# Causal attention layer with output projection and FP6 block-quantised feed-forward

A Trainium2 kernel in raw Bass, and a series of changes to it. Each change is traced through the code, then its result is given.

The kernel computes one layer: projections of x, causal attention over sixteen heads in groups of four, an output projection with bias and residual, and a feed-forward product on block-quantised operands. Python placement code assigns every piece of work to a slot when the kernel is built, and each engine then runs its own program over the same slots, ordered against the others by semaphores only. Scores rotate over three PSUM banks, one bank accumulates probabilities times values, and four ring banks serve, in the order of `USES`, the row-maximum units and all other matrix work. `emptied` makes tensor wait until the use `RING` places earlier has been read by vector or scalar. Scalar takes exponentials and copies, vector reduces and normalises, gpsimd masks and splits, and sync moves data through DRAM scratch.

## The inputs

The reference program's inputs, by name, type and shape:

~~~text
L0_attn_x: float32 [4, 2048, 256]
L0_attn_Wq: float32 [256, 256]
L0_attn_Wk: float32 [256, 256]
L0_attn_Wv: float32 [256, 256]
L0_attn_Wo: float32 [256, 256]
L0_attn_bo: float32 [256]
L0_ffn_weight: float32 [256, 256]
L0_ffn_bias: float32 [256]
~~~

## The kernel

This version passes the check below. Parts that the changes do not touch are left out, as marked.

~~~python
import concourse.bass as bass
from concourse import mybir
from contextlib import ExitStack
F32 = mybir.dt.float32
BF16 = mybir.dt.bfloat16
I32 = mybir.dt.int32
ALU = mybir.AluOpType
ACT = mybir.ActivationFunctionType
AX = mybir.AxisListType
P = 128
B, C, E = 4, 2048, 256
H, D = 16, 16
HG = 4
NG = B * H // HG
CHUNK = 512
NCH = B * C // CHUNK
TILES = CHUNK // P
QC = C // CHUNK
KB = C // P
EH = E // P
LEVELS = 3
ROWS = 6 * D
VW = D + 1
SCALE = 1.0 / float(E) ** 0.5
EPS = 1e-5
MASKED = -1e38
BLOCK = 32
FP6_MAX = 7.5
MIN_SCALE = 1e-30
ROUND = 1.5 * 2.0 ** 20
EXPONENT = 0x7F800000
def key_blocks(qc):
    diagonal, full = [TILES * qc + j for j in range(TILES)], list(range(TILES * qc))
    mixed = []
    for kb in diagonal:
        mixed += [kb] + full[:1]
        full = full[1:]
    return mixed + full
NK = NG * QC
QCS = [k % QC for k in range(NK)]
SIZES = [TILES * (qc + 1) for qc in QCS]
FIRSTS = [sum(SIZES[:k]) for k in range(NK)]
STEPS = [(k, kb) for k in range(NK) for kb in key_blocks(QCS[k])]
NS = len(STEPS)
DIAGONAL = [s for s, (k, kb) in enumerate(STEPS) if kb >= TILES * QCS[k]]
DIAGONAL_NO = {s: n for n, s in enumerate(DIAGONAL)}
GROUP_STEPS = NS // NG
NPROBS = 4
UNITS, UNIT_STEPS = [], []
# ... lines 50 to 56 left out
UNITS_DONE = [sum(1 for u in UNITS if u[0] <= k) for k in range(NK)]
def unit_width(n):
    k, t, c, first, heads = UNITS[n]
    return CHUNK if c < QCS[k] else (t % TILES + 1) * P
PRO = 19
MAX_LEAD = 21
SLOTS = range(-PRO, NS + 200)
def max_steps_until(p):
    if p < 0:
        return max(0, min(4, 2 * (p + PRO - 10))) + max(0, min(8, 2 * (p + PRO - 13)))
    if p < 7:
        return 12 + (p + 1) * 12 // 7
    if p < 20:
        return 24 + (p - 6) * 17 // 13
    return min(NS, p + MAX_LEAD)
UNITS_AT = {p: [n for m in range(max_steps_until(p - 1) if p > -PRO else 0, max_steps_until(p))
                for n in UNIT_STEPS[m]] for p in SLOTS}
MAX_DONE = [min(p for p in SLOTS if max_steps_until(p) >= FIRSTS[k] + SIZES[k]) for k in range(NK)]
AT, FILLED = {}, {}
def at(kind, p):
    return AT.get((kind, p), [])
def room(engine, p):
    busy = 0 <= p < NS
    if engine == "items":
        return 2.0 if busy else 5.0
    if engine == "vector":
        return 0.9 if busy else 6.0
    return (1.6 if p - 1 in DIAGONAL_NO else 2.3) if busy else 6.0
def spend(engine, p, cost):
    FILLED[engine, p] = FILLED.get((engine, p), 0) + cost
def put(engine, p, cost, kind, *which):
    while FILLED.get((engine, p), 0) > 0 and FILLED[engine, p] + cost > room(engine, p):
        p += 1
    spend(engine, p, cost)
    AT.setdefault((kind, p), []).append(which)
    return p
def item(p, cost, *what):
    return put("items", p, cost, *what)
def vector(p, cost, *what):
    return put("vector", p, cost, *what)
def pool(p, cost, *what):
    return put("pool", p, cost, *what)
def sync(p, kind, *which):
    AT.setdefault((kind, p), []).append(which)
def early(n):
    return n < QC
def late(n):
    return n >= NCH - QC
def place_project(n, start):
    quick = early(n)
    gap = 0 if quick else 1
    sync(start, "load_x", n)
    p = vector(start + 1, 0.85, "stats", n, 0)
    p = vector(p, 0.85, "stats", n, 1)
    p = vector(p, 0.65, "moments", n)
    p = pool(p + gap, 0.6, "deviation", n)
    for a in range(2):
        p = (vector(p, 1.1, "quick_normal", n, a) if quick else pool(p, 1.2, "normal", n, a))
    p += 1
    for e in range(EH):
        p = item(p, 0.45, "turn_x", n, e)
    p += 2
    lows = []
    for m, j in ((0, None), (1, 0), (2, None), (3, 1)):
        p = item(max(p, lows[m - 2] if m > 1 else p), 1.75, "project", n, m)
        r = 4 * n + m
        if quick:
            q = vector(p, 1.1, "quick_split", r)
            q = pool(q, 1.8, "split_low", r)
        else:
            q = pool(p + 2, 1.7, "split", r)
            q = pool(q, 1.7, "split_low", r)
        lows.append(q)
        sync(q + 1, "store_qk", r)
        if j is not None:
            p = item(p + gap, 1.75, "project_v", n, j)
        p += gap
    sync(max(p, q) + 1, "store_v", n)
    return max(p, q) + 1
def place_output(n, start):
    quick = late(n)
    gap = 0 if quick else 1
    sync(start, "load_out", n)
    p = start + 2
    for e in range(EH):
        p = item(p, 0.45, "turn_ctx", n, e)
    p += 2 - quick
    for a in range(2):
        p = item(p, 1.95, "attend", n, a)
        spend("vector", p + 1, 0.7)
    p = vector(p + 1, 0.85, "stats2", n, 0)
    p = vector(p, 0.85, "stats2", n, 1)
    p = vector(p, 0.65, "moments2", n)
    p = pool(p + gap, 0.6, "deviation2", n)
    for a in range(2):
        p = (vector(p, 0.85, "quick_normal2", n, a) if quick else pool(p, 1.2, "normal2", n, a))
    for a in range(2):
        p = vector(p + gap * (1 - a), 0.65, "block_max", n, a)
    p = vector(p, 0.6, "scale", n)
    for a in range(2):
        p = (vector(p, 0.6, "quick_divide", n, a) if quick else pool(p + gap * (1 - a), 1.3, "divide", n, a))
    p = vector(p + gap, 0.75, "exponent", n)
    p = vector(p, 0.75, "shift_high", n)
    p = vector(p, 0.75, "shift_low", n)
    q = p
    for a in range(2):
        q = pool(q + gap * (1 - a), 1.35, "odd", n, a)
        q = pool(q, 1.35, "odd_back", n, a)
    for a in range(2):
        if quick:
            p = vector(p, 0.6, "quick_even", n, a)
            p = vector(p, 0.6, "quick_even_back", n, a)
        else:
            q = pool(q, 1.35, "even", n, a)
            q = pool(q, 1.35, "even_back", n, a)
    p = max(p, q)
    for a in range(2):
        p = vector(p + gap * (1 - a), 0.6, "grid", n, a)
    for a in range(2):
        p = pool(p + gap * (1 - a), 1.3, "dequantise", n, a)
    p += 1
    for e in range(EH):
        p = item(p, 0.45, "turn_xd", n, e)
    p += 2 - quick
    for a in range(2):
        p = item(p, 1.95, "feed", n, a)
        spend("vector", p + 1, 0.7)
    sync(p + 2, "store_out", n)
    return p + 2
for k in range(NK):
    p = vector(MAX_DONE[k], 0.3, "maximum", k)
    p = pool(p + 1, 0.9, "split_max", k)
    p = item(p + 1, 0.15, "turn_max", k)
    sync(p + 1, "load_max", k)
    assert p + 3 <= FIRSTS[k] or k < 1, (k, p, FIRSTS[k])
    done_at = FIRSTS[k] + SIZES[k] + 1
    p = item(done_at + 1, 0.45, "turn_acc", k)
    spend("vector", p + 1, 0.7)
    sync(p + 2, "store_ctx", k)
PROJECTED = {}
for n in range(QC):
    PROJECTED[n] = place_project(n, -PRO + 3 * n)
OUT_AT, DONE_AT = {}, {}
for b in range(B):
    if b + 1 < B:
        for c in range(QC):
            n = QC * (b + 1) + c
            PROJECTED[n] = place_project(n, 160 * b + 4 + 30 * c)
            assert PROJECTED[n] + 3 < 160 * b + 138 + 6 * c, (n, PROJECTED[n])
    for c in range(QC):
        n = QC * b + c
        k = (QC * (b + 1) - 1) * QC + c
        ready = FIRSTS[k] + SIZES[k] + 6
        free = DONE_AT[n - 1 if n <= NCH - QC else n - 2] + 1 if n else 0
        if late(n) and c == 1:
            free = OUT_AT[n - 1] + 4
        OUT_AT[n] = max(ready, free)
        DONE_AT[n] = place_output(n, OUT_AT[n])
for g in range(NG):
    for c in range(QC):
        p = max(GROUP_STEPS * (g - 1) + 2 + 3 * c, -PRO)
        n = QC * (g // QC) + c
        p = max(p, PROJECTED[n] + 1)
        sync(p, "load_rows", g, c)
        sync(max(p, GROUP_STEPS * (g - 1) + 5 + 3 * c), "load_values", g, c)
vector(-PRO + 4, 3.0, "weights", 0)
vector(-PRO + 6, 3.0, "weights", 1)
item(-PRO + 10, 0.5, "turn_weights")
SLOTS = range(-PRO, max(p for kind, p in AT) + 3)
SCORE_BANKS, ACC_BANK, RING_BANKS = [0, 1, 2], 3, [4, 5, 6, 7]
RING = len(RING_BANKS)
ITEM_KINDS = ("turn_max", "turn_acc", "turn_x", "project", "project_v", "turn_weights", "turn_ctx", "attend", "turn_xd",
              "feed")
BY_SCALAR = ("turn_x", "project", "project_v", "turn_max", "turn_ctx", "turn_xd")
def share(things, slot, slots):
    return things[slot * len(things) // slots:(slot + 1) * len(things) // slots]
USES = []
UNIT_USE, ITEM_USE, ITEM_NO = {}, {}, {}
n_scalar = n_vector = 0
for p in SLOTS:
    for n in UNITS_AT.get(p, []):
        UNIT_USE[n] = len(USES)
        USES.append(("unit", n + 1))
    for kind in ITEM_KINDS:
        for which in at(kind, p):
            what = (kind, *which)
            ITEM_USE[what] = len(USES)
            if kind in BY_SCALAR:
                n_scalar += 1
# ... lines 246 to 251 left out
def out_set(n):
    return n % 2 if late(n) else 0
def before_in_set(n):
    same = [m for m in range(n) if out_set(m) == out_set(n)]
    return (same[-1] if same else None), len(same)
def layer_kernel(nc, x, wq, wk, wv, wo, bo, wf, bf, out):
    qk_scratch = nc.dram_tensor("qk_scratch", [2, LEVELS, E, B * C], BF16, kind="Internal").ap()
    v_scratch = nc.dram_tensor("v_scratch", [B, QC, H // HG, P, TILES * HG * VW], F32, kind="Internal").ap()
    ctx_scratch = nc.dram_tensor("ctx_scratch", [B, QC, H // HG, P, TILES * HG * D], F32, kind="Internal").ap()
    x_dram = x.rearrange("b (n j p) e -> (b n) p j e", p=P, j=TILES)
    out_dram = out.rearrange("b (n j p) e -> (b n) p j e", p=P, j=TILES)
    with ExitStack() as stack:
        def sbuf(name, shape, dt=F32):
            return stack.enter_context(nc.sbuf_tensor(name, [P] + shape, dt))
        def sem(name):
            return stack.enter_context(nc.semaphore(name))
        ident = sbuf("ident", [P])
        identb = sbuf("identb", [P], BF16)
        maskb = sbuf("maskb", [P], BF16)
        zerob = sbuf("zerob", [CHUNK], BF16)
        onesb = sbuf("onesb", [P], BF16)
        half_power = sbuf("half_power", [TILES])
        w_q = sbuf("w_q", [EH, E])
        w_k = sbuf("w_k", [EH, E])
        w_v = sbuf("w_v", [EH, E])
        w_o = sbuf("w_o", [EH, E])
        w_f = sbuf("w_f", [EH, E])
        w_fT = sbuf("w_fT", [EH, E])
        bias_in = [sbuf(f"bias_in{i}", [E]) for i in range(2)]
        bias_part = sbuf("bias_part", [LEVELS, E], BF16)
        bias_sum = sbuf("bias_sum", [E])
        bias_rows = [sbuf(f"bias_rows{i}", [E], BF16) for i in range(2)]
        k_rows = [sbuf(f"k_rows{u}", [HG, C], BF16) for u in range(2)]
        q_rows = [sbuf(f"q_rows{u}", [QC, HG, CHUNK], BF16) for u in range(2)]
        v_in = [sbuf(f"v_in{u}", [KB, HG * VW]) for u in range(2)]
        probs = [sbuf(f"probs{u}", [HG, CHUNK]) for u in range(NPROBS)]
        acc_sb = sbuf("acc_sb", [CHUNK])
        max_parts = [sbuf(f"max_parts{u}", [HG, TILES, QC]) for u in range(2)]
        neg_rest = [sbuf(f"neg_rest{u}", [HG * TILES]) for u in range(2)]
        neg_max = [sbuf(f"neg_max{u}", [LEVELS, HG * TILES], BF16) for u in range(2)]
# ... lines 292 to 301 left out
        def view(w, n):
            a = taken[0]
            taken[0] += n
            return shop[w][:, a:a + n]
# ... lines 306 to 319 left out
        NB = TILES * E // BLOCK
        HALF = TILES * E // 2
# ... lines 322 to 327 left out
        psum = stack.enter_context(nc.psum_tensor("psum", [P, 8, CHUNK], F32))
        bank = [psum[:, i, :] for i in range(8)]
        acc_bank = bank[ACC_BANK]
        def ring_bank(use):
            return bank[RING_BANKS[use % RING]]
        consts_ready = sem("consts_ready")
# ... lines 334 to 381 left out
        NW = 5
        N_WEIGHTS = NW * 16 + 2 * LEVELS * 16
        def wait(eng, semaphore, value):
            if value > 0:
                eng.wait_ge(semaphore, value)
        def emptied(eng, use):
            if use >= RING:
                by, count = USES[use - RING]
                if by == "unit":
                    eng.wait_ge(unit_used, count)
                elif by == "scalar":
                    eng.wait_ge(scalar_emptied, count)
                else:
                    eng.wait_ge(vector_emptied, count)
        K_STACK = ((0, 3, 0, 1), (3, 2, 0, 1), (5, 1, 0, 1))
        Q_STACK = ((0, 3, 0, 0), (3, 2, 1, 0), (5, 1, 2, 0))
        @block.sync
        def _(sp):
# ... lines 400 to 405 left out
            def load_x(n):
                v = n % 2
                if n >= 2:
                    sp.wait_ge(for_scalar, ITEM_NO["turn_x", n - 2, EH - 1])
                sp.dma_start(x_in[v], x_dram[n]).then_inc(x_loaded[v], 16)
            def store_qk(r):
                n, m = divmod(r, 4)
                sp.wait_ge(low_ready, r + 1)
                sp.dma_start(qk_scratch[m // 2, :, (m % 2) * P:(m % 2 + 1) * P, n * CHUNK:(n + 1) * CHUNK]
                             .rearrange("l p n -> p l n"), parts[r % 2]).then_inc(qk_stored[r % 2], 16)
            def store_v(n):
                v = n % 2
                sp.wait_ge(scalar_emptied, ITEM_NO["project_v", n, 1])
                sp.dma_start(v_scratch[n // QC, n % QC].rearrange("g p n -> p g n"),
                             v_out[v].rearrange("p g j h d -> p g (j h d)")).then_inc(v_stored[v], 16)
            def load_rows(g, c):
# ... lines 422 to 427 left out
                for which, rows, stack_ in ((0, q_rows, Q_STACK), (1, k_rows, K_STACK)):
                    for first, count, part, step in stack_:
                        for r in range(count):
                            src = qk_scratch[which, part + step * r, head_row:head_row + HG * D, tokens:tokens + CHUNK]
                            dst = rows[u][(first + r) * D:(first + r + 1) * D]
                            dst = dst[:, :, c * CHUNK:(c + 1) * CHUNK] if which else dst[:, c, :, :]
                            sp.dma_start(dst, src.rearrange("(h r) n -> r h n", h=HG)).then_inc(kq_loaded[u][c], 16)
            def load_values(g, c):
                u, n = g % 2, QC * (g // QC) + c
# ... lines 437 to 455 left out
            def load_out(n):
# ... lines 457 to 463 left out
                elif w == 1:
                    for u in range(2):
                        sp.wait_ge(qk_stored[u], 16 * 2 * NCH)
                        sp.wait_ge(v_stored[u], 16 * NCH // 2)
                for g in range(H // HG):
                    sp.dma_start(ctx_in[w][:, :, g * HG * D:(g + 1) * HG * D],
                                 ctx_scratch[b, c, g].rearrange("p (j n) -> p j n", j=TILES)
                                 ).then_inc(ctx_loaded[w], 16)
                wait(sp, y_stored[w], 16 * times)
                sp.dma_start(x_mid[w], x_dram[n]).then_inc(x_again[w], 16)
            def store_out(n):
                w = out_set(n)
                sp.wait_ge(vector_emptied, ITEM_NO["feed", n, 1])
                sp.dma_start(out_dram[n], x_mid[w]).then_inc(y_stored[w], 16)
# ... lines 478 to 491 left out
                    load_rows(g, c)
                for g, c in at("load_values", p):
                    load_values(g, c)
                for n, in at("store_out", p):
                    store_out(n)
                for n, in at("load_out", p):
                    load_out(n)
            for w in range(2):
                sp.wait_ge(y_stored[w], 16 * sum(1 for n in range(NCH) if out_set(n) == w))
        @block.gpsimd
        def _(pool):
            nc.gpsimd.memset(ident[:, :], 0.0)
            nc.gpsimd.memset(maskb[:, :], 0.0)
            nc.gpsimd.memset(half_power[:, :], -0.5)
            nc.gpsimd.memset(identb[:, :], 0.0).then_inc(const_step, 1)
            pool.wait_ge(const_step, 1)
            for m in (ident, identb):
                nc.gpsimd.affine_select(out=m[:, :], in_=m[:, :], compare_op=ALU.not_equal, fill=1.0, base=0,
                                        pattern=[[-1, P]], channel_multiplier=1)
            nc.gpsimd.affine_select(out=maskb[:, :], in_=maskb[:, :], compare_op=ALU.is_ge, fill=MASKED, base=0,
                                    pattern=[[-1, P]], channel_multiplier=1).then_inc(consts_ready, 1)
            pool.wait_ge(consts_ready, 1)
            links = [0]
            def link(instruction):
                links[0] += 1
                instruction.then_inc(pool_chain, 1)
                pool.wait_ge(pool_chain, links[0])
            def mask(s):
                k, kb = STEPS[s]
                j = kb - TILES * QCS[k]
                pool.wait_ge(probs_ready, (s + 1) * HG)
                tri = probs[s % NPROBS][:, :, j * P:(j + 1) * P]
                nc.gpsimd.affine_select(out=tri, in_=tri, compare_op=ALU.is_ge, fill=0.0, base=0,
                                        pattern=[[0, HG], [1, P]], channel_multiplier=-1).then_inc(probs_masked, 1)
            def inverse_deviation(inv, mom):
                link(nc.gpsimd.tensor_scalar(inv, mom, EPS, 1.0, ALU.add, ALU.mult))
                return nc.gpsimd.tensor_tensor(out=inv, in0=inv, in1=half_power[:, :], op=ALU.pow)
            def deviation(n):
                pool.wait_ge(moments_ready, n + 1)
                wait(pool, xn_ready, 2 * n)
                inverse_deviation(inv_dev[:, :], moments[:, :, 1]).then_inc(deviation_ready, 1)
            def normal(n, a):
# ... lines 534 to 538 left out
            def split(r):
                v = r % 2
                pool.wait_ge(scalar_emptied, ITEM_NO["project", r // 4, r % 4])
                wait(pool, qk_stored[v], 16 * (r // 2))
                link(nc.gpsimd.tensor_copy(parts[v][:, 0, :], proj[v]))
                nc.gpsimd.tensor_tensor(out=proj[v], in0=proj[v], in1=parts[v][:, 0, :], op=ALU.subtract
# ... lines 545 to 580 left out
            def blocks(t, a):
                return t[:, a * HALF:(a + 1) * HALF].rearrange("p (a b) -> p a b", b=BLOCK)
            def per_block(s, a):
                return s[:, a * NB // 2:(a + 1) * NB // 2, None].broadcast_to([P, NB // 2, BLOCK])
# ... lines 585 to 589 left out
            def half(t, a):
                return t[:, a * HALF:(a + 1) * HALF]
# ... lines 592 to 599 left out
            def odd_back(n, a):
                w = out_set(n)
                nc.gpsimd.tensor_tensor(out=half(odd_sum[w], a), in0=half(odd_sum[w], a), in1=half(shift_hi[w], a),
                                        op=ALU.subtract).then_inc(odd_ready, 1)
# ... lines 604 to 611 left out
            def even_back(n, a):
                w = out_set(n)
                nc.gpsimd.tensor_tensor(out=half(grid[w], a), in0=half(grid[w], a), in1=half(shift_lo[w], a),
                                        op=ALU.subtract).then_inc(even_ready, 1)
# ... lines 616 to 620 left out
            for u in range(2):
                nc.gpsimd.memset(k_rows[u][ROWS:ROWS + LEVELS, :, :], 1.0).then_inc(rows_of_ones, 1)
                pool.wait_ge(rows_of_ones, u + 1)
            for p in SLOTS:
# ... lines 625 to 650 left out
                for n, a in at("dequantise", p):
                    dequantise(n, a)
        @block.scalar
        def _(act):
            act.wait_ge(zeros_ready, 1)
            def probabilities(s, h):
                k, kb = STEPS[s]
                a = max(kb - TILES * QCS[k], 0) * P
                n = s * HG + h
                if h == 0:
                    wait(act, values_done, s - NPROBS + 1)
                act.wait_ge(scores_ready, n + 1)
                nc.scalar.activation(probs[s % NPROBS][:, h, a:CHUNK], bank[SCORE_BANKS[n % 3]][:, a:CHUNK], ACT.Exp,
                                     scale=SCALE).then_inc(probs_ready, 1)
            def copy_acc(k):
                act.wait_ge(values_done, FIRSTS[k] + SIZES[k])
                if k:
                    act.wait_ge(for_vector, ITEM_NO["turn_acc", k - 1])
                nc.scalar.copy(acc_sb[:, :], acc_bank).then_inc(acc_copied, 1)
            def take_turned_max(k):
                act.wait_ge(for_scalar, ITEM_NO["turn_max", k])
                wait(act, row_loaded[k % 2], 48 * (k // 2))
                nc.scalar.copy(max_rows[k % 2][0:LEVELS * HG * TILES, :],
                               ring_bank(ITEM_USE["turn_max", k])[0:LEVELS * HG * TILES, :].bitcast(BF16)[:, 0:P]
                               ).then_inc(scalar_emptied, 1)
            def take_turned_x(n, e):
                act.wait_ge(for_scalar, ITEM_NO["turn_x", n, e])
                nc.scalar.copy(xnT[n % 2][:, e, :], ring_bank(ITEM_USE["turn_x", n, e])).then_inc(scalar_emptied, 1)
            def take_projected(n, m):
                r = 4 * n + m
                act.wait_ge(for_scalar, ITEM_NO["project", n, m])
                wait(act, low_ready, r - 1)
                nc.scalar.copy(proj[r % 2], ring_bank(ITEM_USE["project", n, m])).then_inc(scalar_emptied, 1)
            def take_projected_v(n, j):
                act.wait_ge(for_scalar, ITEM_NO["project_v", n, j])
                wait(act, v_stored[n % 2], 16 * (n // 2))
                nc.scalar.copy(v_out[n % 2][:, :, 2 * j:2 * j + 2, :, 0:D],
                               ring_bank(ITEM_USE["project_v", n, j])
                               .rearrange("p (j g h d) -> p g j h d", j=2, g=H // HG, h=HG)
                               ).then_inc(scalar_emptied, 1)
            def take_turned_ctx(n, e):
# ... lines 692 to 694 left out
                if before is not None:
                    act.wait_ge(for_vector, ITEM_NO["feed", before, 1])
                nc.scalar.copy(outT[w][:, e, :], ring_bank(ITEM_USE["turn_ctx", n, e])).then_inc(scalar_emptied, 1)
            def take_turned_xd(n, e):
                act.wait_ge(for_scalar, ITEM_NO["turn_xd", n, e])
                act.wait_ge(for_vector, ITEM_NO["attend", n, 1])
                nc.scalar.copy(outT[out_set(n)][:, e, :], ring_bank(ITEM_USE["turn_xd", n, e])
                               ).then_inc(scalar_emptied, 1)
            def take_items(p):
                for k, in at("turn_max", p):
                    take_turned_max(k)
                for n, e in at("turn_x", p):
                    take_turned_x(n, e)
                for n, m in at("project", p):
                    take_projected(n, m)
                for n, j in at("project_v", p):
                    take_projected_v(n, j)
                for n, e in at("turn_ctx", p):
                    take_turned_ctx(n, e)
                for n, e in at("turn_xd", p):
                    take_turned_xd(n, e)
            for p in SLOTS:
                if p == 0:
                    act.wait_ge(wf_ready, 1)
                for h in range(HG):
                    if 0 <= p < NS:
                        probabilities(p, h)
                    if h == 0:
                        take_items(p - 1)
                for k in range(NK):
                    if p == FIRSTS[k] + SIZES[k] + 1:
                        copy_acc(k)
        @block.vector
        def _(dve):
            for u in range(2):
                nc.vector.memset(v_out[u][:, :, :, :, D:VW], 1.0)
            for u in range(2):
                nc.vector.memset(bias_rows[u][:, :], 0.0)
            nc.vector.memset(onesb[:, :], 1.0)
            nc.vector.memset(zerob[:, :], 0.0).then_inc(zeros_ready, 1)
            links = [0]
            def link(instruction):
                links[0] += 1
                instruction.then_inc(vector_chain, 1)
                dve.wait_ge(vector_chain, links[0])
            WB = EH * E // BLOCK
            wf_flat = w_f[:, :, :].rearrange("p e n -> p (e n)")
            w_lo, w_hi, w_even, w_odd = (probs[0][:, h, :] for h in range(HG))
            def split_bias():
                dve.wait_ge(weights_loaded, N_WEIGHTS)
                dve.wait_ge(consts_ready, 1)
                dve.wait_ge(zeros_ready, 1)
                L = slice(0, LEVELS)
# ... lines 748 to 759 left out
            def scale_weights():
# ... lines 761 to 763 left out
                link(nc.vector.tensor_scalar(scale, amax, 1.0 / FP6_MAX, MIN_SCALE, ALU.mult, ALU.max))
                link(nc.vector.reciprocal(inv, scale))
                link(nc.vector.tensor_tensor(out=t3, in0=t3, in1=inv[:, :, None].broadcast_to([P, WB, BLOCK]),
                                             op=ALU.mult))
                link(nc.vector.tensor_scalar(w_lo.bitcast(I32), wf_flat.bitcast(I32), EXPONENT, None,
                                             ALU.bitwise_and))
                link(nc.vector.tensor_scalar(w_hi, w_lo, 1.0, ROUND + 0.125, ALU.max, ALU.mult))
                link(nc.vector.tensor_scalar(w_lo, w_lo, 1.0, ROUND, ALU.max, ALU.mult))
            def round_weights():
                for total, shift in ((w_even, w_lo), (w_odd, w_hi)):
                    link(nc.vector.tensor_tensor(out=total, in0=wf_flat, in1=shift, op=ALU.add))
                    link(nc.vector.tensor_tensor(out=total, in0=total, in1=shift, op=ALU.subtract))
                link(nc.vector.tensor_tensor(out=w_even, in0=w_even, in1=w_odd, op=ALU.min))
                nc.vector.tensor_tensor(out=wf_flat.rearrange("p (a b) -> p a b", b=BLOCK),
                                        in0=w_even.rearrange("p (a b) -> p a b", b=BLOCK),
                                        in1=block_scale[0][:, 0:WB][:, :, None].broadcast_to([P, WB, BLOCK]),
                                        op=ALU.mult).then_inc(wf_ready, 1)
            def take_unit(n):
                k, t, c, first, heads = UNITS[n]
                width = unit_width(n)
                dve.wait_ge(unit_ready, n + 1)
                nc.vector.tensor_reduce(max_parts[k % 2][:, first:first + heads, t % TILES, c],
                                        ring_bank(UNIT_USE[n])[:, 0:heads * width]
                                        .rearrange("p (h n) -> p h n", h=heads), AX.X, ALU.max).then_inc(unit_used, 1)
            def maximum(k):
                dve.wait_ge(unit_used, UNITS_DONE[k])
                wait(dve, neg_ready, k - 1)
                nc.vector.tensor_reduce(neg_rest[k % 2][:, :].rearrange("p (h t) -> p h t", h=HG),
                                        max_parts[k % 2][:, :, :, 0:QCS[k] + 1], AX.X, ALU.max, negate=True
                                        ).then_inc(max_ready, 1)
            def normalise(k):
                turned = ring_bank(ITEM_USE["turn_acc", k]).rearrange("p (j h d) -> p j h d", j=TILES, h=HG)
                dve.wait_ge(for_vector, ITEM_NO["turn_acc", k])
                nc.vector.reciprocal(inv_den[:, :, :], turned[:, :, :, D]).then_inc(den_inverted, 1)
                dve.wait_ge(den_inverted, k + 1)
                wait(dve, ctx_stored[k % 2], 16 * (k // 2))
                nc.vector.tensor_tensor(out=ctx_out[k % 2][:, :, :, :], in0=turned[:, :, :, 0:D],
                                        in1=inv_den[:, :, :, None].broadcast_to([P, TILES, HG, D]),
                                        op=ALU.mult).then_inc(vector_emptied, 1)
            def take_turned_weights():
                dve.wait_ge(for_vector, ITEM_NO["turn_weights",])
                nc.vector.tensor_copy(w_fT[:, :, :], ring_bank(ITEM_USE["turn_weights",])
                                      .rearrange("p (e n) -> p e n", e=EH)).then_inc(vector_emptied, 1)
            def add_to_x(n, a, what):
# ... lines 808 to 810 left out
                nc.vector.tensor_tensor(out=mine, in0=ring_bank(ITEM_USE[what, n, a])
                                        .rearrange("p (j e) -> p j e", e=E), in1=mine, op=ALU.add
                                        ).then_inc(vector_emptied, 1)
            def take_items(p):
                for k, in at("turn_acc", p):
                    normalise(k)
                for nothing in at("turn_weights", p):
                    take_turned_weights()
                for n, a in at("attend", p):
                    dve.wait_ge(x_again[out_set(n)], 16 * (before_in_set(n)[1] + 1))
                    add_to_x(n, a, "attend")
                for n, a in at("feed", p):
                    add_to_x(n, a, "feed")
            def statistics(n, a):
                dve.wait_ge(x_loaded[n % 2], 16 * (n // 2 + 1))
                for j in (2 * a, 2 * a + 1):
                    ins = nc.vector.bn_stats(stats[:, j, :], x_in[n % 2][:, j, :])
                link(ins)
            def moments_of(n):
                wait(dve, xn_ready, 2 * n)
                for j in range(TILES):
                    ins = nc.vector.bn_aggr(moments[:, j, :], stats[:, j, :])
# ... lines 833 to 839 left out
            def quick_split(r):
                v = r % 2
                dve.wait_ge(scalar_emptied, ITEM_NO["project", r // 4, r % 4])
                wait(dve, qk_stored[v], 16 * (r // 2))
                link(nc.vector.tensor_copy(parts[v][:, 0, :], proj[v]))
                nc.vector.tensor_tensor(out=proj[v], in0=proj[v], in1=parts[v][:, 0, :], op=ALU.subtract
# ... lines 846 to 871 left out
            def half(t, a):
                return t[:, a * HALF:(a + 1) * HALF]
            def blocks(t, a):
                return half(t, a).rearrange("p (a b) -> p a b", b=BLOCK)
# ... lines 876 to 908 left out
            def shift_low(n):
                w = out_set(n)
                nc.vector.tensor_scalar(shift_lo[w], shift_lo[w], 1.0, ROUND, ALU.max, ALU.mult
                                        ).then_inc(shifts_ready, 1)
# ... lines 913 to 920 left out
            def quick_even_back(n, a):
                w = out_set(n)
                nc.vector.tensor_tensor(out=half(grid[w], a), in0=half(grid[w], a), in1=half(shift_lo[w], a),
                                        op=ALU.subtract).then_inc(even_ready, 1)
            def lower(n, a):
                w = out_set(n)
                dve.wait_ge(even_ready, 2 * n + a + 1)
                dve.wait_ge(odd_ready, 2 * n + a + 1)
                nc.vector.tensor_tensor(out=half(grid[w], a), in0=half(grid[w], a), in1=half(odd_sum[w], a),
                                        op=ALU.min).then_inc(grid_ready, 1)
            def projection_work(p):
                for n, a in at("stats", p):
                    statistics(n, a)
                for n, in at("moments", p):
                    moments_of(n)
                for n, a in at("quick_normal", p):
                    quick_normal(n, a)
                for r, in at("quick_split", p):
                    quick_split(r)
            def output_work(p):
                for n, a in at("stats2", p):
                    statistics2(n, a)
                for n, in at("moments2", p):
                    moments_of2(n)
                for n, a in at("quick_normal2", p):
                    quick_normal2(n, a)
                for n, a in at("block_max", p):
                    largest_of_blocks(n, a)
                for n, in at("scale", p):
                    scales(n)
                for n, a in at("quick_divide", p):
                    quick_divide(n, a)
                for n, in at("exponent", p):
                    exponent(n)
                for n, in at("shift_high", p):
                    shift_high(n)
                for n, in at("shift_low", p):
                    shift_low(n)
                for n, a in at("quick_even", p):
                    quick_even(n, a)
                for n, a in at("quick_even_back", p):
                    quick_even_back(n, a)
                for n, a in at("grid", p):
                    lower(n, a)
            for p in SLOTS:
                units = UNITS_AT.get(p, [])
                for i in range(4):
                    for n in share(units, i, 4):
                        take_unit(n)
                    if i == 0:
                        take_items(p - 1)
                    if i == (1 if p >= 0 else 3):
                        projection_work(p)
                    if i == 2:
                        output_work(p)
                for k, in at("maximum", p):
                    maximum(k)
                for step, in at("weights", p):
                    if step == 0:
                        split_bias()
                        scale_weights()
                    else:
                        round_weights()
        @block.tensor
        def _(pe):
            pe.wait_ge(consts_ready, 1)
            pe.wait_ge(weights_loaded, N_WEIGHTS)
            pe.wait_ge(zeros_ready, 1)
            nc.tensor.matmul(acc_bank, zerob[:, 0:P], zerob[:, :], start=True, stop=True)
            def unit(n):
                k, t, c, first, heads = UNITS[n]
                g, qc = divmod(k, QC)
                u, width = g % 2, unit_width(n)
                if n == UNITS_DONE[k - 1] * (k > 0):
                    pe.wait_ge(kq_loaded[u][qc], 192 * (g // 2 + 1))
                emptied(pe, UNIT_USE[n])
                dst = ring_bank(UNIT_USE[n])
                for i in range(heads):
                    ins = nc.tensor.matmul(dst[:, i * width:(i + 1) * width],
                                           q_rows[u][0:ROWS, qc, first + i, t % TILES * P:(t % TILES + 1) * P],
                                           k_rows[u][0:ROWS, first + i, c * CHUNK:c * CHUNK + width],
                                           start=True, stop=c < qc)
                    if c == qc:
                        ins = nc.tensor.matmul(dst[:, (i + 1) * width - P:(i + 1) * width], identb[:, :], maskb[:, :],
                                               start=False, stop=True)
                ins.then_inc(unit_ready, 1)
            def scores(s, h):
                k, kb = STEPS[s]
                g, qc = divmod(k, QC)
                u, a, n = g % 2, max(kb - TILES * qc, 0) * P, s * HG + h
                if s == FIRSTS[k] and h == 0:
                    pe.wait_ge(row_loaded[k % 2], 48 * (k // 2 + 1))
                    if k == 0:
                        pe.wait_ge(rows_of_ones, 2)
                wait(pe, probs_ready, n - 2)
                nc.tensor.matmul(bank[SCORE_BANKS[n % 3]][:, a:CHUNK],
                                 k_rows[u][0:ROWS + LEVELS, h, kb * P:(kb + 1) * P],
                                 q_rows[u][0:ROWS + LEVELS, qc, h, a:CHUNK],
                                 start=True, stop=True).then_inc(scores_ready, 1)
            def values(s):
                k, kb = STEPS[s]
                g, qc = divmod(k, QC)
                u, a = g % 2, max(kb - TILES * qc, 0) * P
                if s in DIAGONAL_NO:
                    pe.wait_ge(probs_masked, DIAGONAL_NO[s] + 1)
                else:
                    pe.wait_ge(probs_ready, (s + 1) * HG)
                if s == FIRSTS[k]:
                    pe.wait_ge(v_loaded[u][qc], 16 * (g // 2 + 1))
                    wait(pe, acc_copied, k)
                for h in range(HG):
                    ins = nc.tensor.matmul(psum[32 * h:32 * h + VW, ACC_BANK, a:CHUNK],
                                           v_in[u][:, kb, h * VW:(h + 1) * VW], probs[s % NPROBS][:, h, a:CHUNK],
                                           start=s == FIRSTS[k], stop=s == FIRSTS[k] + SIZES[k] - 1)
                ins.then_inc(values_done, 1)
# ... lines 1036 to 1072 left out
            def project_v(n, j):
                pe.wait_ge(scalar_emptied, ITEM_NO["turn_x", n, EH - 1])
                use = ITEM_USE["project_v", n, j]
                emptied(pe, use)
                linear(use, (2 * j, 2 * j + 1), xnT[n % 2], w_v, True).then_inc(for_scalar, 1)
            def turn_weights():
                pe.wait_ge(wf_ready, 1)
# ... lines 1080 to 1086 left out
            def bias(use, i):
                nc.tensor.matmul(ring_bank(use), onesb[:, :], bias_rows[i][:, None, :].broadcast_to([P, 2, E]),
                                 start=True, stop=False)
            def attend(n, a):
# ... lines 1091 to 1094 left out
                bias(use, 0)
                linear(use, (2 * a, 2 * a + 1), outT[out_set(n)], w_o, False).then_inc(for_vector, 1)
            def feed(n, a):
                pe.wait_ge(scalar_emptied, ITEM_NO["turn_xd", n, EH - 1])
# ... lines 1099 to 1101 left out
                bias(use, 1)
                linear(use, (2 * a, 2 * a + 1), outT[out_set(n)], w_fT, False).then_inc(for_vector, 1)
            def items(p):
                for k, in at("turn_max", p):
                    turn_max(k)
                for k, in at("turn_acc", p):
                    turn_acc(k)
                for n, e in at("turn_x", p):
                    pe.wait_ge(xn_ready, 2 * n + 2)
                    turn_tiles(ITEM_USE["turn_x", n, e], x_in[n % 2], e)
                for n, m in at("project", p):
                    project(n, m)
                for n, j in at("project_v", p):
                    project_v(n, j)
                for nothing in at("turn_weights", p):
                    turn_weights()
                for n, e in at("turn_ctx", p):
                    pe.wait_ge(ctx_loaded[out_set(n)], 16 * H // HG * (before_in_set(n)[1] + 1))
                    turn_tiles(ITEM_USE["turn_ctx", n, e], ctx_in[out_set(n)], e)
                for n, a in at("attend", p):
                    attend(n, a)
                for n, e in at("turn_xd", p):
                    pe.wait_ge(xd_ready, 2 * n + 2)
                    turn_tiles(ITEM_USE["turn_xd", n, e],
                               grid[out_set(n)].rearrange("p (j e) -> p j e", j=TILES), e)
                for n, a in at("feed", p):
                    feed(n, a)
            for p in SLOTS:
                units = UNITS_AT.get(p, [])
                for h in range(HG):
                    if 0 <= p < NS:
                        scores(p, h)
                    for n in share(units, h, HG):
                        unit(n)
                    if h == 1 and 0 <= p - 2 < NS:
                        values(p - 2)
                items(p)
_INS = ["L0_attn_x", "L0_attn_Wq", "L0_attn_Wk", "L0_attn_Wv", "L0_attn_Wo", "L0_attn_bo", "L0_ffn_weight",
        "L0_ffn_bias"]
def kernel(**inputs):
    import numpy as np
    import concourse.bacc as bacc
    from concourse import mybir as mb
    from concourse.bass_utils import run_bass_kernel_spmd
    nc = bacc.Bacc("TRN2", target_bir_lowering=False, num_devices=1)
    arrays, args = {}, []
    for name in _INS:
        a = np.ascontiguousarray(inputs[name])
        arrays[f"in_{name}"] = a
        args.append(nc.dram_tensor(f"in_{name}", a.shape, mb.dt.from_np(a.dtype), kind="ExternalInput").ap())
    out = nc.dram_tensor("out", (B, C, E), F32, kind="ExternalOutput").ap()
# ... lines 1153 to 1156 left out
~~~

## The check

Each version is built for the chip and then run in the instruction-level simulator with its race detector on. The run must end, and the outputs must be finite and agree with the reference within bounds. A version can fail by a data race (a PSUM bank conflict among them), a semaphore race, a deadlock, NaN or inf, wrong values, a read of memory that it has not written, or a refusal by the build. The simulator fills memory that was never written with NaN and refuses most reads of bytes that still belong to an earlier tile.

## Change 1, to the kernel above

~~~diff
--- before.py
+++ after.py
@@ -196,7 +196,8 @@
 PROJECTED = {}
 for n in range(QC):
     PROJECTED[n] = place_project(n, -PRO + 3 * n)
-OUT_AT, DONE_AT = {}, {}
+OUT_AT = {}
+ends = 0
 for b in range(B):
     if b + 1 < B:
         for c in range(QC):
@@ -207,11 +208,12 @@
         n = QC * b + c
         k = (QC * (b + 1) - 1) * QC + c
         ready = FIRSTS[k] + SIZES[k] + 6
-        free = DONE_AT[n - 1 if n <= NCH - QC else n - 2] + 1 if n else 0
-        if late(n) and c == 1:
-            free = OUT_AT[n - 1] + 4
-        OUT_AT[n] = max(ready, free)
-        DONE_AT[n] = place_output(n, OUT_AT[n])
+        if late(n):
+            OUT_AT[n] = ready if c == 0 else max(ready, OUT_AT[n - 1] + 4)
+            ends = place_output(n, OUT_AT[n])
+        else:
+            OUT_AT[n] = max(ready, ends + 1 if n else 0)
+            ends = place_output(n, OUT_AT[n])
 for g in range(NG):
     for c in range(QC):
         p = max(GROUP_STEPS * (g - 1) + 2 + 3 * c, -PRO)
~~~

The change drops DONE_AT, starts the first late output chunk when its context is ready, and starts each later one at least four slots after its predecessor. Two things are to be checked: whether sync issues store_out for the earlier chunk of an out_set before load_out waits on y_stored[w] for it, and whether outT, grid and odd_sum of a set are rewritten only after the chunk before has finished with them.

`before_in_set(12)` counts chunks 0 to 11 in set 0, so `load_out(12)` meets `wait(sp, y_stored[w], 16 * times)` at 16 × 12 = 192. Its slot is now `ready` alone: `FIRSTS[60] + SIZES[60] + 6` = 610. Chunks 4 to 11 still follow each other by `ends + 1`. Chunk 4 starts at 291, but `project` and `project_v` of chunk 11 already hold item slots 295 and 296, so its `store_out` lands at 333. Each later chunk, threaded between the `turn_acc` and `maximum` slots, costs 40 more: 373, 413, and so on to 613 for chunk 11.

Sync runs one program in order. At slot 610 it waits with eleven stores counted, 176, while the twelfth, `store_out(11)`, stands behind that wait. Sync waits for itself. Chunk 14 has the same fault, `load_out` at 630 against `store_out(12)` no earlier than 640, but sync never gets there.

`outT` is not overwritten early: scalar first waits for `ITEM_NO["feed", before, 1]`, and `grid` and `odd_sum` are refilled further down that chain.

Verdict: it deadlocks.

Result: the version deadlocked.

~~~text
DeadlockException: Deadlock detected!
simulate(): machine quiescent with 13 timeline(s) still parked — deadlock:
  Core 0: SP waits for an instruction of its own.
  Core 0: SP is stuck at I-1886 (DMACopy, kernel.py:475): y_stored0 (Sem168) is 176 and must be >= 192. SP I-1888 (DMACopy, kernel.py:479) would add 16, but comes 1 instruction after this wait, on the same engine; 2 more instructions would add to it.
  Core 0: ACT is stuck at I-10650 (Activation, kernel.py:665): scores_ready (Sem146) is 2460 and must be >= 2461. PE I-33042 (Matmult, kernel.py:1018) would add 1, but comes 6 instructions after I-33034, where PE is stuck; 99 more instructions would add to it.
  C
~~~

## Change 2, to the kernel above

~~~diff
--- before.py
+++ after.py
@@ -80,7 +80,7 @@
     if engine == "items":
         return 2.0 if busy else 5.0
     if engine == "vector":
-        return 0.9 if busy else 6.0
+        return (0.9 if UNITS_AT[p] else 2.6) if busy else 6.0
     return (1.6 if p - 1 in DIAGONAL_NO else 2.3) if busy else 6.0
 def spend(engine, p, cost):
     FILLED[engine, p] = FILLED.get((engine, p), 0) + cost
@@ -223,8 +223,8 @@
 vector(-PRO + 6, 3.0, "weights", 1)
 item(-PRO + 10, 0.5, "turn_weights")
 SLOTS = range(-PRO, max(p for kind, p in AT) + 3)
-SCORE_BANKS, ACC_BANK, RING_BANKS = [0, 1, 2], 3, [4, 5, 6, 7]
-RING = len(RING_BANKS)
+SCORE_BANKS, ACC_BANK, RING_BANKS = [0, 1, 2, 3], 4, [5, 6, 7]
+NSCORE, RING = len(SCORE_BANKS), len(RING_BANKS)
 ITEM_KINDS = ("turn_max", "turn_acc", "turn_x", "project", "project_v", "turn_weights", "turn_ctx", "attend", "turn_xd",
               "feed")
 BY_SCALAR = ("turn_x", "project", "project_v", "turn_max", "turn_ctx", "turn_xd")
@@ -660,7 +660,7 @@
                 if h == 0:
                     wait(act, values_done, s - NPROBS + 1)
                 act.wait_ge(scores_ready, n + 1)
-                nc.scalar.activation(probs[s % NPROBS][:, h, a:CHUNK], bank[SCORE_BANKS[n % 3]][:, a:CHUNK], ACT.Exp,
+                nc.scalar.activation(probs[s % NPROBS][:, h, a:CHUNK], bank[SCORE_BANKS[n % NSCORE]][:, a:CHUNK], ACT.Exp,
                                      scale=SCALE).then_inc(probs_ready, 1)
             def copy_acc(k):
                 act.wait_ge(values_done, FIRSTS[k] + SIZES[k])
@@ -964,11 +964,10 @@
                     lower(n, a)
             for p in SLOTS:
                 units = UNITS_AT.get(p, [])
+                take_items(p - 1)
                 for i in range(4):
                     for n in share(units, i, 4):
                         take_unit(n)
-                    if i == 0:
-                        take_items(p - 1)
                     if i == (1 if p >= 0 else 3):
                         projection_work(p)
                     if i == 2:
@@ -1012,8 +1011,8 @@
                     pe.wait_ge(row_loaded[k % 2], 48 * (k // 2 + 1))
                     if k == 0:
                         pe.wait_ge(rows_of_ones, 2)
-                wait(pe, probs_ready, n - 2)
-                nc.tensor.matmul(bank[SCORE_BANKS[n % 3]][:, a:CHUNK],
+                wait(pe, probs_ready, n - NSCORE + 1)
+                nc.tensor.matmul(bank[SCORE_BANKS[n % NSCORE]][:, a:CHUNK],
                                  k_rows[u][0:ROWS + LEVELS, h, kb * P:(kb + 1) * P],
                                  q_rows[u][0:ROWS + LEVELS, qc, h, a:CHUNK],
                                  start=True, stop=True).then_inc(scores_ready, 1)
@@ -1133,7 +1132,8 @@
                         scores(p, h)
                     for n in share(units, h, HG):
                         unit(n)
-                    if h == 1 and 0 <= p - 2 < NS:
+                    if h == 1 and p % 2 and 0 <= p - 3 < NS:
+                        values(p - 3)
                         values(p - 2)
                 items(p)
 _INS = ["L0_attn_x", "L0_attn_Wq", "L0_attn_Wk", "L0_attn_Wv", "L0_attn_Wo", "L0_attn_bo", "L0_ffn_weight",
~~~

The change rotates scores over four banks, leaves three RING_BANKS, issues values in pairs at odd slots, enlarges some vector slots, and calls vector's take_items before the units. Two things are to be checked: whether probabilities can pass its values_done wait before tensor needs the resulting probs_ready, and whether vector and scalar empty ring banks in an order that never leaves tensor's emptied waiting on later work.

At odd p tensor issues `values(p - 3)` and `values(p - 2)` after `scores(p, 1)`. Before that, p - 3 of them are issued for odd p and p - 2 for even p, and `probabilities(p, 0)` waits for p - 3. In slot p, `scores` waits for `probs_ready` n - 3, at most 4p, which step p - 1 supplies. Both sides index banks by n % 4, and n - 3 covers the read for n - 4, the bank's last reader.

Each ring use waits for the one three before it. Vector empties its items of slot p - 1 at the head of slot p, before any `take_unit`. Scalar empties its own after `probabilities(p, 0)`, which needs `scores(p, 0)`, and tensor issues that ahead of slot p's units. The placement gives no slot from 0 to 639 more than three items; slot 174 has `turn_acc` and two `turn_x`. So an item waits for a unit of its slot or for earlier work, never for an item of its own slot. Before slot 0 and from slot 640 on scalar has no exponentials to wait in. Before 0 `projection_work` follows all four shares, and from 620 on vector has no units, so it reaches its items of a slot without needing any later use.

Verdict: it passes the check.

Result: the version passed the check.

## Change 3, to the kernel above

~~~diff
--- before.py
+++ after.py
@@ -24,6 +24,7 @@
 SCALE = 1.0 / float(E) ** 0.5
 EPS = 1e-5
 MASKED = -1e38
+LOWEST = -3e38
 BLOCK = 32
 FP6_MAX = 7.5
 MIN_SCALE = 1e-30
@@ -80,7 +81,7 @@
     if engine == "items":
         return 2.0 if busy else 5.0
     if engine == "vector":
-        return 0.9 if busy else 6.0
+        return (0.9 if UNITS_AT[p] else 2.6) if busy else 6.0
     return (1.6 if p - 1 in DIAGONAL_NO else 2.3) if busy else 6.0
 def spend(engine, p, cost):
     FILLED[engine, p] = FILLED.get((engine, p), 0) + cost
@@ -267,7 +268,8 @@
             return stack.enter_context(nc.semaphore(name))
         ident = sbuf("ident", [P])
         identb = sbuf("identb", [P], BF16)
-        maskb = sbuf("maskb", [P], BF16)
+        causal = sbuf("causal", [CHUNK])
+        masked = sbuf("masked", [CHUNK])
         zerob = sbuf("zerob", [CHUNK], BF16)
         onesb = sbuf("onesb", [P], BF16)
         half_power = sbuf("half_power", [TILES])
@@ -501,14 +503,15 @@
         @block.gpsimd
         def _(pool):
             nc.gpsimd.memset(ident[:, :], 0.0)
-            nc.gpsimd.memset(maskb[:, :], 0.0)
+            nc.gpsimd.memset(causal[:, :], 0.0)
             nc.gpsimd.memset(half_power[:, :], -0.5)
             nc.gpsimd.memset(identb[:, :], 0.0).then_inc(const_step, 1)
             pool.wait_ge(const_step, 1)
             for m in (ident, identb):
                 nc.gpsimd.affine_select(out=m[:, :], in_=m[:, :], compare_op=ALU.not_equal, fill=1.0, base=0,
                                         pattern=[[-1, P]], channel_multiplier=1)
-            nc.gpsimd.affine_select(out=maskb[:, :], in_=maskb[:, :], compare_op=ALU.is_ge, fill=MASKED, base=0,
+            triangle = causal[:, CHUNK - P:CHUNK]
+            nc.gpsimd.affine_select(out=triangle, in_=triangle, compare_op=ALU.is_ge, fill=MASKED, base=0,
                                     pattern=[[-1, P]], channel_multiplier=1).then_inc(consts_ready, 1)
             pool.wait_ge(consts_ready, 1)
             links = [0]
@@ -782,6 +785,16 @@
                 k, t, c, first, heads = UNITS[n]
                 width = unit_width(n)
                 dve.wait_ge(unit_ready, n + 1)
+                if c == QCS[k]:
+                    if n == 0:
+                        dve.wait_ge(consts_ready, 1)
+                    for i in range(heads):
+                        mine = ring_bank(UNIT_USE[n])[:, i * width:(i + 1) * width]
+                        ins = nc.vector.tensor_tensor_reduce(
+                            out=mine, in0=mine, in1=causal[:, CHUNK - width:CHUNK], scale=1.0, scalar=LOWEST, op0=ALU.add, op1=ALU.max,
+                            accum_out=max_parts[k % 2][:, first + i, t % TILES, c:c + 1])
+                    ins.then_inc(unit_used, 1)
+                    return
                 nc.vector.tensor_reduce(max_parts[k % 2][:, first:first + heads, t % TILES, c],
                                         ring_bank(UNIT_USE[n])[:, 0:heads * width]
                                         .rearrange("p (h n) -> p h n", h=heads), AX.X, ALU.max).then_inc(unit_used, 1)
@@ -999,10 +1012,7 @@
                     ins = nc.tensor.matmul(dst[:, i * width:(i + 1) * width],
                                            q_rows[u][0:ROWS, qc, first + i, t % TILES * P:(t % TILES + 1) * P],
                                            k_rows[u][0:ROWS, first + i, c * CHUNK:c * CHUNK + width],
-                                           start=True, stop=c < qc)
-                    if c == qc:
-                        ins = nc.tensor.matmul(dst[:, (i + 1) * width - P:(i + 1) * width], identb[:, :], maskb[:, :],
-                                               start=False, stop=True)
+                                           start=True, stop=True)
                 ins.then_inc(unit_ready, 1)
             def scores(s, h):
                 k, kb = STEPS[s]
~~~

The change replaces the mask matmul on diagonal units with a tensor_tensor_reduce on vector that adds causal in place, and enlarges vector slots without units. Two things are to be checked: whether accum_out leaves in max_parts each row's maximum over its allowed keys only, and whether the single unit_used increment comes after all heads are done with the ring bank.

`causal` is zero except in its last 128 columns, where `affine_select` keeps column j of row p if p - j ≥ 0 and fills `MASKED` elsewhere. A diagonal unit's last 128 columns are the diagonal block, and `causal[:, CHUNK - width:CHUNK]` lines up with them. Allowed keys get 0.0 added and stay exact; forbidden ones fall to about -1e38. The diagonal key is always allowed, and `LOWEST` lies below both, so `accum_out` is the maximum over allowed keys. Unit 0 is diagonal and waits for `consts_ready`; later units follow it. One tensor input is in PSUM and the write is fp32, both legal by the Trainium skill, "PSUM — Partial Sum Buffer".

The heads use disjoint columns `i * width` to `(i + 1) * width`. Vector's queue is strict FIFO by that same page, and only the last head's instruction raises `unit_used`. Tensor's `emptied` and `maximum` wait for that count. Each matmul is a complete group, `start=True, stop=True`, so no open sum loses its bits.

Of the busy slots, 20 and those from 620 on lack units; nothing moves into slot 20, and `output_work` keeps its order from 620 on.

Verdict: it passes the check.

Result: the version passed the check.
